# A change to a kernel

A Trainium2 kernel in raw Bass. Each change is traced through the code before it is run; then its result is given, and at the end why.

## The inputs

From the reference program:

~~~python
kernel_name = 'mk_seq_postln_d1_jaxref_r4_4be0c8'
_drawn_inputs = setup_inputs
def setup_inputs(seed: int=0):
    np.random.seed(seed)
    _w = jnp.asarray
    def _L0_attn_setup():
        import jax, jax.numpy as jnp
        import numpy as np
        D_MODEL = 256
        NHEAD = 16
        WIN = 128
        key = jax.random.key(seed)
        k0, k1, k2 = jax.random.split(key, 3)
        B, S = (4, 1024)
        x = jax.random.normal(k0, (B, S, D_MODEL), dtype=jnp.float32)
        Wqkv = jax.random.normal(k1, (D_MODEL, 3 * D_MODEL), dtype=jnp.float32) * 0.02
        bqkv = jnp.zeros((3 * D_MODEL,), dtype=jnp.float32)
        Wout = jax.random.normal(k2, (D_MODEL, D_MODEL), dtype=jnp.float32) * 0.02
        bout = jnp.zeros((D_MODEL,), dtype=jnp.float32)
        return {'x': x, 'Wqkv': Wqkv, 'bqkv': bqkv, 'Wout': Wout, 'bout': bout}
    _L0_attn_in = _L0_attn_setup()
    def _L0_ffn_setup():
        import jax, jax.numpy as jnp
        import numpy as np
        EPS = 1e-05
        def _quantize(W):
            gamma = jnp.mean(jnp.abs(W))
            return jnp.clip(jnp.round(W / (gamma + EPS)), -1.0, 1.0)
        key = jax.random.key(seed)
        k_x, k_w1, k_b1, k_w2, k_b2 = jax.random.split(key, 5)
        n_embd = 256
        d_ff = 4 * n_embd
        B, S = (4, 1024)
        bound1 = 1.0 / np.sqrt(n_embd)
        bound2 = 1.0 / np.sqrt(d_ff)
        x = jax.random.normal(k_x, (B, S, n_embd), dtype=jnp.float32)
        W1 = jax.random.uniform(k_w1, (d_ff, n_embd), jnp.float32, -bound1, bound1)
        b1 = jax.random.uniform(k_b1, (d_ff,), jnp.float32, -bound1, bound1)
        W2 = jax.random.uniform(k_w2, (n_embd, d_ff), jnp.float32, -bound2, bound2)
        b2 = jax.random.uniform(k_b2, (n_embd,), jnp.float32, -bound2, bound2)
        return {'x': x, 'W1': W1, 'b1': b1, 'W2': W2, 'b2': b2}
    _L0_ffn_in = _L0_ffn_setup()
    _d = {'L0_attn_x': _L0_attn_in['x'], 'L0_attn_Wqkv': _L0_attn_in['Wqkv'], 'L0_attn_bqkv': _L0_attn_in['bqkv'], 'L0_attn_Wout': _L0_attn_in['Wout'], 'L0_attn_bout': _L0_attn_in['bout'], 'L0_ffn_W1': _L0_ffn_in['W1'], 'L0_ffn_b1': _L0_ffn_in['b1'], 'L0_ffn_W2': _L0_ffn_in['W2'], 'L0_ffn_b2': _L0_ffn_in['b2']}
    _x0 = _d['L0_attn_x']
    _d['L0_attn_x'] = jax.random.normal(jax.random.fold_in(jax.random.key(seed), 1), (16, 512, 256), dtype=_x0.dtype)
    del _x0
    return _d
def setup_inputs(seed=0):
    import zlib
    import numpy as np
    out = dict(_drawn_inputs(seed))
    spreads = {'L0_attn_bqkv': (0.0, 0.1), 'L0_attn_bout': (0.0, 0.1)}
    factors = {'L0_attn_Wqkv': 8.0, 'L0_ffn_b1': 21.92, 'L0_ffn_b2': 64.0}
    for name, (base, spread) in spreads.items():
        noise = np.random.default_rng([zlib.crc32(name.encode()), seed]).standard_normal(out[name].shape)
        drawn = base * np.exp(spread * noise) if base else spread * noise
        out[name] = jnp.asarray(drawn.astype(out[name].dtype))
    for name, factor in factors.items():
        out[name] = (out[name] * factor).astype(out[name].dtype)
    return out
~~~

## The kernel

This version passes the check below. Parts that the changes do not touch are left out, as marked.

~~~python
from contextlib import ExitStack
import concourse.bass as bass
from concourse import mybir
F32 = mybir.dt.float32
F32R = mybir.dt.float32r
ALU = mybir.AluOpType
ACT = mybir.ActivationFunctionType
P = 128
B, S, D = 16, 512, 256
H, DH, W = 16, 16, 128
FF = 1024
NB = S // W
KC = D // P
FC = FF // P
QUADS = H // 4
TB = S // P
EPS = 1e-5
SCALE = 1.0 / 16.0
MASKED = -1e30
CONSTANTS = 10
PCOL = {1: (0, 384, 0, 384), 2: (768, 384, 128, 384), 3: (1536, 512, 256, 256), 0: (1792, 512, 0, 256)}
PW = 2560
SIDE = [
    [("qk", 0), "nmt", "pva", "pvb", ("vp", 0), "ut", ("vp", 1), ("ot", 0), ("ot", 1), ("qk", 1), ("op", 0),
     ("op", 1)],
    [("ln1", 0), ("ln1", 1), ("ln1", 2), ("qk", 2), "nmt", ("ln1", 3), "pva", "pvb", ("x1", 0), ("x1", 1),
     ("x1", 2), ("x1", 3), "ut", ("x1t", 0), ("x1t", 1), ("qk", 3), ("f1", 0, 0)],
    [("f1", 0, 1), ("xs", 0), "nmt", ("f1", 0, 2), ("xs", 1), ("f1", 0, 3), "pva", "pvb", ("f2", 0), "ut",
     ("f1", 1, 0)],
    [("f1", 1, 1), "nmt", "xr", ("ln2", 0), ("ln2", 1), ("f1", 1, 2), ("f1", 1, 3), "pva", "pvb",
     ("f2", 1), "ut", ("ln2", 2), ("ln2", 3)],
]
COST = {"qk": (3072, 6), "vp": (3072, 12), "op": (3072, 12), "ut": (1024, 4), "ot": (1024, 4), "x1t": (1024, 4),
        "nmt": (256, 1), "f1": (2560, 10), "f2": (8192, 32), "pva": (2200, 1), "pvb": (2200, 1)}
UNITS = 12
BLOCKS = ((1,), (2,), (3, 0))
N_MAX = 3
RUN = 2
RUNS_AT = (0.5, 0.92)
LAG = {"ln1": 1, "ln2": 1, "qk": 1, "ot": 1, "x1t": 0, "f1": 0, "op": 1, "ut": 0, "f2": 1}
N_SHARED = 6 - N_MAX
USES_BANK = {"pva", "ut", "qk", "ot", "op", "vp", "x1t", "f1", "f2", "nmt"}
POST = {"ot", "op", "ln1", "x1", "x1t", "f1", "f2", "ln2"}
def name_of(step):
    return step if isinstance(step, str) else step[0]
def banks():
    out, n = {}, 0
    for v in range(QUADS):
        for step in SIDE[v]:
            if name_of(step) in USES_BANK:
                out[(v, step)] = n % N_SHARED
                n += 1
        out[(v, "pvb")] = out[(v, "pva")]
    return out
NEEDS = {"ot": "ut", "op": "ot", "f1": "x1t", "f2": "f1"}
def weave():
    out = []
    for v in range(QUADS):
        total = sum(COST.get(name_of(s), (0, 0))[0] for s in SIDE[v])
        units = []
        for i in range(UNITS):
            pos = (i // RUN * RUN + RUNS_AT[0]) / UNITS * total * RUNS_AT[1]
            units += [(pos, "scores", i), (pos, "max", i)]
        at, slot = 0, []
        for s in SIDE[v]:
            cost, places = COST.get(name_of(s), (0, 0))
            slot.append([(int((pos - at) / cost * places), kind, i)
                         for pos, kind, i in units if cost and at <= pos < at + cost])
            at += cost
        out.append(slot)
    return out
BANK = banks()
WOVEN = weave()
def stages(at):
    if at is None:
        return True, True, True, True
    return 0 <= at < B, 1 <= at <= B, 0 <= at + 1 < B, 0 <= at + 2 < B
def row_of(v, step, at):
    attn, post, nxt, nxt2 = stages(at)
    name = name_of(step)
    if name in POST:
        return (-1, None) if post else None
    if name in ("qk", "vp"):
        return (1, None) if nxt else None
    if name == "xs":
        return (2, None) if nxt2 else None
    if name == "xr":
        return (0, None) if attn else None
    if name == "nmt":
        if v < 3:
            return (0, v + 1) if attn else None
        return (1, 0) if nxt else None
    if v == 0:
        return (-1, 3) if post else None
    return (0, v - 1) if attn else None
def max_quad(v, at):
    attn, _, nxt, _ = stages(at)
    if v < 2:
        return (0, v + 2) if attn else None
    return (1, v - 2) if nxt else None
def dve_order(v):
    out, late, maxima = [], [], 0
    def due(now):
        while late and late[0][0] <= now:
            out.append(("side", late.pop(0)[1]))
    for step, woven in zip(SIDE[v], WOVEN[v]):
# ... lines 107 to 109 left out
        for _, kind, i in woven:
# ... lines 111 to 114 left out
        after = late[-1][0] + 1 if late and name_of(late[-1][1]) == name_of(step) in ("ln1", "ln2") else 0
# ... lines 116 to 119 left out
def steps(eng, step):
    for at in (-2, -1, 0, 1):
        step(at, at)
    with eng.Fori(2, B - 2) as b:
        step(b, None)
    for at in (B - 2, B - 1, B):
        step(at, at)
def in_register(eng, count):
    if isinstance(count, int):
        return count
    reg = eng.alloc_register()
    eng.reg_mov(reg, count)
    return eng.snap(reg)
def postln_layer(nc, xT, x, wqkv, bqk, bv, wout, bout, w1T, b1, w2T, b2, out):
    ctx = ExitStack()
    with ctx:
        def sb(name, shape, dt=F32):
            return ctx.enter_context(nc.sbuf_tensor(name, shape, dt))
        def sem(name):
            return ctx.enter_context(nc.semaphore(name))
        WQKV = [sb("wqkv_hi", [P, KC, 3 * D], F32R), sb("wqkv_lo", [P, KC, 3 * D], F32R)]
        WOUT = [sb("wout_hi", [P, KC, D], F32R), sb("wout_lo", [P, KC, D], F32R)]
# ... lines 142 to 145 left out
        BQK = sb("bqk", [P, 4])
        BV = sb("bv_cols", [P, KC])
        BOUT = sb("bout_rep", [P, D])
        B2 = sb("b2_rep", [P, D])
        IDN = sb("identity", [P, P])
        ONES = sb("ones", [P, P])
        BAND = sb("band", [P, 3 * W])
        XRAW = sb("x_raw", [P, KC, S])
        XT = [sb("xT_hi", [P, KC, S], F32R), sb("xT_lo", [P, KC, S], F32R)]
        QK = [[sb(f"qk{j}_hi", [P, S], F32R), sb(f"qk{j}_lo", [P, S], F32R)] for j in range(4)]
        SQ = sb("q_stack", [P, 8, S], F32R)
        SK = sb("k_stack", [P, 8, S], F32R)
        VN = sb("v_next", [P, TB, D])
        VAUG = sb("v_aug", [P, QUADS, TB, 4, 32])
        PR = sb("probs", [P, 2, 2, PW])
        U = sb("u", [P, S])
        RC = sb("recip", [P, TB * 4])
        ON = sb("o_norm", [P, TB, D])
        OT = [sb("oT_hi", [P, KC, S], F32R), sb("oT_lo", [P, KC, S], F32R)]
        Y = sb("y", [P, TB, D])
        X1 = sb("x1", [P, TB, D])
        X1T = [sb("x1T_hi", [P, KC, S], F32R), sb("x1T_lo", [P, KC, S], F32R)]
        HID = [sb("hid_hi", [P, FC, S // 2], F32R), sb("hid_lo", [P, FC, S // 2], F32R)]
        RMAX = sb("rmax", [P, 4, NB])
        NMW = sb("neg_max", [P, P])
        NM = NMW[:, 0:8 * NB].rearrange("p (a g n) -> p a g n", a=2, g=4)
        NMT = sb("neg_maxT", [8 * NB, 2, W], F32R)
        ST = sb("ln_stats", [P, TB, 6])
        MV1 = sb("ln1_mv", [P, TB, 2])
        MV2 = sb("ln2_mv", [P, TB, 2])
        VE = sb("var_eps", [P, TB])
        HALF = sb("minus_half", [P, TB])
        RS1 = sb("ln1_rstd", [P, TB])
        NEG1 = sb("ln1_neg_mean", [P, TB])
        NMR1 = sb("ln1_neg_mean_rstd", [P, TB])
        RS2 = sb("ln2_rstd", [P, TB])
        ABS = sb("abs_sums", [P, 3])
        THR = sb("thresholds", [P, 4])
        def bank(name):
            return ctx.enter_context(nc.psum_tensor(name, [P, 512], F32))
        PST = [bank("st_a"), bank("st_b")]
        PMX = [bank(f"mx{i}") for i in range(N_MAX)]
        PG = [bank(f"shared{n}") for n in range(N_SHARED)]
        FLAT = "p c n -> p (c n)"
        PRF = PR[:, 1].rearrange("p g w -> p (g w)")
        HALF_W = KC * FF // 2
        WQRAW = PRF[:, 0:KC * 3 * D].rearrange("p (c n) -> p c n", c=KC)
        WORAW = PRF[:, KC * 3 * D:KC * 4 * D].rearrange("p (c n) -> p c n", c=KC)
# ... lines 194 to 197 left out
        QTMP = X1T[0][:, :, :].rearrange(FLAT)
        QUANTISED = [(1, 0), (1, 1), (0, 1), (0, 0)]
# ... lines 200 to 203 left out
        s_const = sem("constants")
# ... lines 205 to 225 left out
        s_mxf = sem("max_scores_full")
        s_mxr = sem("max_read")
        s_nmh = sem("neg_max_hi")
        s_nm = sem("neg_max_done")
        s_nmtf = sem("neg_maxT_full")
        s_nmt = sem("neg_maxT_done")
# ... lines 232 to 239 left out
        s_on = sem("o_norm_done")
        s_otf = sem("oT_full")
        s_oth = sem("oT_hi_done")
        s_otl = sem("oT_lo_done")
# ... lines 244 to 248 left out
        s_mv1 = sem("ln1_mv_done")
        s_ve = sem("var_eps_done")
        s_rs1 = sem("ln1_rstd_done")
        s_nmr = sem("neg_mean_rstd")
        s_x1 = sem("x1_done")
        s_x1tf = sem("x1T_full")
        s_x1h = sem("x1T_hi_done")
        s_x1l = sem("x1T_lo_done")
        s_x1b = sem("x1_biased")
        s_f1f = sem("ffn1_full")
        s_hh = sem("hidden_hi_done")
        s_hl = sem("hidden_lo_done")
# ... lines 261 to 269 left out
        def _(sp):
# ... lines 271 to 273 left out
            def more_weights():
                for k in range(2):
                    sp.dma_start(W1RAW[k], w1T[P * k:P * k + P]).then_inc(s_w1, 16)
                w2_place = PRF[:, W2AT:W2AT + 2 * HALF_W].rearrange("p (c n) -> p c n", c=FC)
                sp.dma_start(w2_place, w2T.rearrange("(c p) n -> p c n", p=P)).then_inc(s_w2, 16)
                sp.dma_start(WORAW, wout.rearrange("(c p) n -> p c n", p=P)).then_inc(s_wo, 16)
                sp.dma_start(B1R, b1[None, :]).then_inc(s_wo, 16)
                sp.dma_start(BOUT[:, :], bout[None, :].to_broadcast([P, D])).then_inc(s_b2, 16)
                sp.dma_start(B2[:, :], b2[None, :].to_broadcast([P, D])).then_inc(s_b2, 16)
            def stack(r, v, first):
                c, ih = v // 2, v % 2
                sp.wait_ge(s_qkh, 4 * r + 2 * c + 2)
                sp.wait_ge(s_qkl, 4 * r + 2 * c + 2)
                if not first:
                    sp.wait_ge(s_stf, 12 * (4 * r - 4 + v) + 12)
                half = slice(64 * ih, 64 * ih + 64)
                heads = slice(4 * ih, 4 * ih + 4)
                for dst, j, terms in ((SQ, 2 * c, (0, 1, 0)), (SK, 2 * c + 1, (0, 0, 1))):
                    for t, part in enumerate(terms):
                        rows = slice(64 * c + 16 * t, 64 * c + 16 * t + 16)
                        sp.dma_start(dst[rows, heads, :].bitcast(F32), QK[j][part][half, :].bitcast(F32)).then_inc(s_stk[v], 16)
            def step(b, at):
# ... lines 296 to 308 left out
                for v in range(QUADS):
# ... lines 310 to 315 left out
                    if v == 2 and attn:
                        if at == 0:
                            sp.wait_ge(s_b1, 16)
                        else:
                            sp.wait_ge(s_x1, 4 * b)
                        sp.dma_start(Y[:, :, :], x[bass.ds(b, 1)].rearrange("a (t p) d -> p (a t) d", p=P)) \
                            .then_inc(s_xr, 16)
                    q = row_of(v, "nmt", at)
                    if q is not None:
                        r, vq = b + q[0], q[1]
                        sp.wait_ge(s_nmt, 4 * r + vq + 1)
                        c, ih = vq // 2, vq % 2
                        rows = SQ[64 * c + 48:64 * c + 50, 4 * ih:4 * ih + 4, :].bitcast(F32)
                        sp.dma_start(rows.rearrange("a g (n q) -> a (g n) q", n=NB), NMT[:, vq % 2].bitcast(F32)).then_inc(s_nmin[vq], 16)
                if post:
                    store(b, 1)
            def store(b, hf):
                sp.wait_ge(s_o, 4 * (b - 1) + 2 * hf + 2)
                sp.dma_start(out[bass.ds(b - 1, 1), 256 * hf:256 * hf + 256].rearrange("a (t p) d -> p (a t) d", p=P),
                             X1[:, 2 * hf:2 * hf + 2, :]).then_inc(s_od, 16)
# ... lines 336 to 338 left out
        def _(pe):
# ... lines 340 to 342 left out
            def weight_totals():
                pe.wait_ge(s_abs, 3)
                pe.matmul(PMX[0][:, 0:2], ONES[:, :], ABS[:, 0:2], start=True, stop=False)
                pe.matmul(PMX[0][:, 0:1], ONES[:, :], ABS[:, 2:3], start=False, stop=True).then_inc(s_gam, 1)
                pe.wait_ge(s_thr, 1)
            reader = [None] * N_SHARED
            def bank_free(n, b):
                if reader[n] is not None:
                    s, per_row, count, dr = reader[n]
                    pe.wait_ge(s, per_row * (b + dr) + count)
                return PG[n]
# ... lines 354 to 368 left out
            def max_scores(r, v, i, first):
# ... lines 370 to 373 left out
                    pe.wait_ge(s_stk[v], 96 * r + 96)
                if not (first and v == 0 and i < N_MAX):
                    pe.wait_ge(s_mxr, 12 * (4 * r + v) + i - N_MAX + 1)
                for m in BLOCKS[u]:
                    _, _, k0, n = PCOL[m]
                    col = n * (m == 0)
                    mm = pe.matmul(PMX[i % N_MAX][:, col:col + n], SQ[rows, hd, W * m:W * m + W],
                                   SK[rows, hd, k0:k0 + n], start=True, stop=True)
                mm.then_inc(s_mxf, 1)
            def split3(ps, lhs, rhs, passed):
                terms = [(a, z, kc) for kc in range(KC) for a, z in ((0, 0), (1, 0), (0, 1))]
                for n, (a, z, kc) in enumerate(terms):
                    passed()
                    mm = pe.matmul(ps, lhs(a, kc), rhs(z, kc), start=(n == 0), stop=(n == len(terms) - 1))
                return mm
            def side_work(v, step, b, dr, vq, at, passed):
                name = name_of(step)
# ... lines 391 to 393 left out
                if n is not None:
                    G = PG[n] if name == "pvb" else bank_free(n, b)
# ... lines 396 to 410 left out
                elif name == "ut":
                    pe.wait_ge(s_u, 4 * r + vq + 1)
                    for t in range(TB):
                        passed()
                        mm = pe.transpose(G[:, P * t:P * t + P], U[:, P * t:P * t + P], IDN[:, :])
                    mm.then_inc(s_utf, 1)
                    reader[n] = (s_on, 4, vq + 1, dr)
                elif name == "nmt":
                    pe.wait_ge(s_nm, 4 * r + vq + 1)
                    pe.transpose(G[:, 0:W], NMW[:, :], IDN[:, :]) \
                        .then_inc(s_nmtf, 1)
                    reader[n] = (s_nmt, 4, vq + 1, dr)
                elif name == "qk":
                    j = step[1]
                    if j == 0:
# ... lines 426 to 438 left out
                    reader[n] = (s_v, 2, i + 1, dr)
                elif name == "ot":
                    i = step[1]
                    pe.wait_ge(s_on, 4 * r + 4)
                    for t in range(TB):
                        passed()
                        mm = pe.transpose(G[:, P * t:P * t + P], ON[:, t, P * i:P * i + P], IDN[:, :])
                    mm.then_inc(s_otf, 1)
                    reader[n] = (s_otl, 2, i + 1, dr)
                elif name == "op":
                    i = step[1]
                    pe.wait_ge(s_oth, 2 * r + 2)
                    pe.wait_ge(s_otl, 2 * r + 2)
                    if first and i == 0:
                        pe.wait_ge(s_wsplit_h, 2)
                        pe.wait_ge(s_wsplit_l, 2)
                    for t in (2 * i, 2 * i + 1):
                        mm = split3(G[:, D * (t % 2):D * (t % 2) + D],
                                    lambda a, kc: OT[a][:, kc, P * t:P * t + P],
                                    lambda z, kc: WOUT[z][:, kc, :], passed)
                    mm.then_inc(s_opf, 1)
                    reader[n] = (s_y, 2, i + 1, dr)
                elif name == "x1t":
                    i = step[1]
                    pe.wait_ge(s_x1, 4 * r + 4)
                    for t in range(TB):
                        passed()
                        mm = pe.transpose(G[:, P * t:P * t + P], X1[:, t, P * i:P * i + P], IDN[:, :])
                    mm.then_inc(s_x1tf, 1)
                    reader[n] = (s_x1l, 2, i + 1, dr)
                elif name == "f1":
                    hf, p = step[1], step[2]
                    pe.wait_ge(s_x1h, 2 * r + 2)
                    pe.wait_ge(s_x1l, 2 * r + 2)
                    if first and hf == 0 and p == 0:
                        pe.wait_ge(s_quant, 4)
                        pe.wait_ge(s_wsplit_h, 3)
                        pe.wait_ge(s_b1, 16)
                    for k, f in enumerate((2 * p, 2 * p + 1)):
                        ps = G[:, 256 * k:256 * k + 256]
                        passed()
                        pe.matmul(ps, B1[:, P * f:P * f + P], ONES2[:, :], start=True, stop=False)
                        for kc in range(KC):
                            for a in range(2):
                                passed()
                                mm = pe.matmul(ps, W1Q[:, kc, P * f:P * f + P],
                                               X1T[a][:, kc, 256 * hf:256 * hf + 256],
                                               start=False, stop=(kc == KC - 1 and a == 1))
                    mm.then_inc(s_f1f, 1)
                    reader[n] = (s_hl, 8, 4 * hf + p + 1, dr)
                elif name == "f2":
                    hf = step[1]
                    pe.wait_ge(s_hh, 8 * r + 4 * hf + 4)
                    pe.wait_ge(s_hl, 8 * r + 4 * hf + 4)
                    for t in range(2):
                        for f in range(FC):
                            for a in range(2):
                                passed()
                                mm = pe.matmul(G[:, D * t:D * t + D], HID[a][:, f, P * t:P * t + P],
                                               W2Q[:, f, :], start=(f == 0 and a == 0),
# ... lines 499 to 510 left out
                        def units(until):
                            for place, kind, i in woven:
                                if places[0] <= place < until:
                                    if kind == "scores" and attn:
                                        scores(b, v, i, at)
                                    elif kind == "max" and q is not None:
                                        max_scores(b + q[0], q[1], i, at == -1)
                            places[0] = until
                        def passed():
                            units(places[0] + 1)
# ... lines 521 to 530 left out
        def _(act):
            act.wait_ge(s_wq, 16)
            act.activation(WQKV[0][:, :, :], WQRAW, ACT.Identity).then_inc(s_wsplit_h, 1)
            def weight_sums(i):
                if i == 0:
                    act.wait_ge(s_w1, 32)
                    for k in range(2):
                        act.activation(W1Q[:, k, :], W1RAW[k], ACT.Abs, accum_out=ABS[:, 2 * k:2 * k + 1]) \
                            .then_inc(s_abs, 1)
                else:
                    act.wait_ge(s_w2, 16)
                    raw = PRF[:, W2AT:W2AT + 2 * HALF_W]
                    act.activation(W2Q[:, :, :].rearrange(FLAT), raw, ACT.Abs, accum_out=ABS[:, 1:2]).then_inc(s_abs, 1)
            def other_weights():
                act.wait_ge(s_wo, 32)
                act.wait_ge(s_const, CONSTANTS)
                act.activation(WOUT[0][:, :, :], WORAW, ACT.Identity).then_inc(s_wsplit_h, 1)
                act.activation(B1[0:1, :], B1R, ACT.Identity).then_inc(s_wsplit_h, 1)
            def exp(b, v, i, at):
                q = 4 * b + v
                g, u = i // 3, i % 3
                if i == 0 and not (at == 0 and v < 2):
                    act.wait_ge(s_pvf, q - 1)
                if at == 0 and v == 1 and i == 0:
                    act.wait_ge(s_wsplit_l, 3)
                    act.wait_ge(s_quant, 2)
                first, n = ((0, 384), (768, 384), (1536, 512))[u]
                lo = first + n * (g % 2)
                act.wait_ge(s_stf, 12 * q + i + 1)
                act.activation(PR[:, v % 2, g // 2, lo:lo + n], PST[i % 2][:, 0:n], ACT.Exp, scale=SCALE) \
                    .then_inc(s_exp, 1)
            def side_work(v, step, b, dr, vq, at):
# ... lines 563 to 566 left out
                G = PG[n] if n is not None else None
# ... lines 568 to 584 left out
                elif name == "vp":
# ... lines 586 to 589 left out
                    act.activation(VN[:, 2 * i:2 * i + 2, :].rearrange("p t d -> p (t d)"), G[:, :],
                                   ACT.Identity).then_inc(s_v, 1)
                elif name == "nmt":
                    q = 4 * r + vq
                    act.wait_ge(s_nmtf, q + 1)
                    if not (first and vq < 2):
                        act.wait_ge(s_nmin[(vq + 2) % 4], 16 * r + (0 if vq < 2 else 16))
                    act.activation(NMT[:, vq % 2], G[0:8 * NB, 0:W], ACT.Identity).then_inc(s_nmt, 1)
                elif name == "pvb":
                    q = 4 * r + vq
                    act.wait_ge(s_pvf, q + 1)
                    if not (first and vq == 0):
                        act.wait_ge(s_utf, q)
                    act.activation(U[:, :], G[:, :], ACT.Identity).then_inc(s_u, 1)
                elif name == "ot":
                    i = step[1]
                    act.wait_ge(s_otf, 2 * r + i + 1)
                    if not first:
                        act.wait_ge(s_opf, 2 * r)
                    act.activation(OT[0][:, i, :], G[:, :], ACT.Identity, bias=BV[:, i:i + 1]).then_inc(s_oth, 1)
                elif name == "x1" and step[1] % 2 == 0:
                    t = step[1]
                    act.wait_ge(s_nmr, 2 * r + 2)
                    if not first:
                        act.wait_ge(s_od, 32 * r)
                    act.activation(X1[:, t, :], Y[:, t, :], ACT.Identity, bias=NMR1[:, t:t + 1],
                                   scale=RS1[:, t:t + 1]).then_inc(s_x1, 1)
                elif name == "x1t":
                    i = step[1]
                    act.wait_ge(s_x1tf, 2 * r + i + 1)
                    if not first:
                        act.wait_ge(s_f1f, 8 * r)
                    act.activation(X1T[0][:, i, :], G[:, :], ACT.Identity).then_inc(s_x1h, 1)
                elif name == "f1":
                    hf, p = step[1], step[2]
# ... lines 625 to 627 left out
                    act.activation(HID[0][:, 2 * p:2 * p + 2, :].rearrange("p f t -> p (f t)"), G[:, :],
                                   ACT.Relu).then_inc(s_hh, 1)
            def step(b, at):
                attn = stages(at)[0]
                for v in range(QUADS):
                    if at == -1 and v == 0:
                        weight_sums(0)
                    for k, (step, woven) in enumerate(zip(SIDE[v], WOVEN[v])):
                        if at == -1 and v == 0 and k == 1:
                            weight_sums(1)
                            other_weights()
                        for _, kind, i in woven:
                            if kind == "scores" and attn:
                                exp(b, v, i, at)
                        row = row_of(v, step, at)
                        if row is not None:
                            side_work(v, step, b, *row, at)
            steps(act, step)
        @block.vector
        def _(dve):
            dve.memset(ONES[:, :], 1.0).then_inc(s_const, 1)
            dve.memset(VAUG[:, :, :, :, :], 1.0).then_inc(s_const, 1)
            dve.memset(NMW[:, :], 0.0).then_inc(s_const, 1)
            dve.wait_ge(s_wsplit_h, 1)
            dve.tensor_tensor(WQKV[1][:, :, :], WQRAW, WQKV[0][:, :, :].bitcast(F32), ALU.subtract) \
                .then_inc(s_wsplit_l, 1)
            def other_weights():
                dve.wait_ge(s_wsplit_h, 3)
                dve.tensor_tensor(WOUT[1][:, :, :], WORAW, WOUT[0][:, :, :].bitcast(F32), ALU.subtract) \
                    .then_inc(s_wsplit_l, 1)
                dve.tensor_tensor(Y[0:1, :, :].rearrange("p t d -> p (t d)"), B1R, B1[0:1, :].bitcast(F32),
                                  ALU.subtract).then_inc(s_wsplit_l, 1)
            def thresholds():
                dve.wait_ge(s_gam, 1)
                dve.tensor_scalar(THR[:, 0:2], PMX[0][:, 0:2], 1.0 / (D * FF), EPS, ALU.mult, ALU.add) \
                    .then_inc(s_dconst, 1)
                dve.wait_ge(s_dconst, 1)
                dve.tensor_scalar(THR[:, 2:4], THR[:, 0:2], -0.5, None, ALU.mult).then_inc(s_dconst, 1)
                dve.wait_ge(s_dconst, 2)
                dve.tensor_scalar(THR[:, 0:2], THR[:, 0:2], 0.5, None, ALU.mult).then_inc(s_thr, 1)
            def quantise(n):
                i, k = QUANTISED[n]
                raw = (W1RAW, W2RAW)[i][k]
                ternary = (W1Q, W2Q)[i][:, :, :].rearrange(FLAT)[:, HALF_W * k:HALF_W * (k + 1)]
                dve.wait_ge(s_thr, 1)
                if n > 0:
                    dve.wait_ge(s_quant, n)
                dve.tensor_scalar(QTMP, raw, THR[:, 2 + i:3 + i], None, ALU.is_lt).then_inc(s_dconst, 1)
                dve.wait_ge(s_dconst, 3 + n)
                dve.scalar_tensor_tensor(ternary, raw, THR[:, i:i + 1], QTMP.bitcast(F32), ALU.is_gt,
                                         ALU.subtract).then_inc(s_quant, 1)
# ... lines 679 to 693 left out
            def neg_max(r, v, first):
                q = 4 * r + v
                dve.wait_ge(s_mxr, 12 * q + 12)
                if not (first and v == 0):
                    dve.wait_ge(s_nmtf, q)
                dve.tensor_scalar(NM[:, 0].bitcast(F32R), RMAX[:, :, :], -1.0, None, ALU.mult) \
                    .then_inc(s_nmh, 1)
                dve.wait_ge(s_nmh, q + 1)
                dve.scalar_tensor_tensor(NM[:, 1], RMAX[:, :, :], -1.0, NM[:, 0], ALU.mult,
                                         ALU.subtract).then_inc(s_nm, 1)
            def side_work(v, step, b, dr, vq, at):
# ... lines 705 to 708 left out
                G = PG[n] if n is not None else None
# ... lines 710 to 733 left out
                elif name == "ot":
                    i = step[1]
                    dve.wait_ge(s_oth, 2 * r + i + 1)
                    dve.scalar_tensor_tensor(OT[1][:, i, :], G[:, :], BV[:, i:i + 1], OT[0][:, i, :].bitcast(F32),
                                             ALU.add, ALU.subtract) \
                        .then_inc(s_otl, 1)
                elif name == "op":
                    i = step[1]
# ... lines 742 to 746 left out
                elif name == "ln1":
                    if not first:
                        dve.wait_ge(s_mv2, 4 * r)
                        dve.wait_ge(s_x1, 4 * r)
                    t = step[1]
                    dve.wait_ge(s_y, 2 * r + 1 + t // 2)
                    dve.bn_stats(ST[:, t, :], Y[:, t, :]).then_inc(s_st1, 1)
                    for t in {0: (), 3: (2, 3)}.get(t, (t - 1,)):
                        count = in_register(dve, 4 * r + 1 + t)
                        dve.wait_ge(s_const, CONSTANTS)
                        dve.wait_ge(s_st1, count)
                        dve.bn_aggr(MV1[:, t, :], ST[:, t, :]).then_inc(s_mv1, 1)
                elif name == "x1" and step[1] % 2 == 1:
                    t = step[1]
                    dve.wait_ge(s_rs1, r + 1)
                    if not first:
                        dve.wait_ge(s_od, 32 * r)
                    dve.tensor_scalar(X1[:, t, :], Y[:, t, :], MV1[:, t, 0:1], RS1[:, t:t + 1],
                                      ALU.subtract, ALU.mult).then_inc(s_x1, 1)
                elif name == "x1t":
                    i = step[1]
                    dve.wait_ge(s_x1h, 2 * r + i + 1)
                    dve.tensor_tensor(X1T[1][:, i, :], G[:, :], X1T[0][:, i, :].bitcast(F32), ALU.subtract) \
                        .then_inc(s_x1l, 1)
                elif name == "f1":
                    hf, p = step[1], step[2]
                    dve.wait_ge(s_hh, 8 * r + 4 * hf + p + 1)
                    pair = [h[:, 2 * p:2 * p + 2, :].rearrange("p f t -> p (f t)") for h in HID]
                    dve.scalar_tensor_tensor(pair[1], G[:, :], 0.0, pair[0].bitcast(F32), ALU.max,
# ... lines 776 to 822 left out
        def _(pool):
# ... lines 824 to 852 left out
            def v_in_place(r, v, first):
                count = in_register(pool, 4 * (r - 1) + v + 1)
                made = in_register(pool, 2 * r + 2)
                pool.wait_ge(s_const, CONSTANTS)
                pool.wait_ge(s_v, made)
                if not first:
                    pool.wait_ge(s_pvf, count)
                pool.tensor_copy(VAUG[:, v, :, :, 0:DH],
                                 VN[:, :, 64 * v:64 * v + 64].rearrange("p t (g d) -> p t g d", g=4)) \
                    .then_inc(s_va, 1)
            def side_work(v, step, b, dr, vq, at):
                name = name_of(step)
                r = b + dr
                first = at is not None and at + dr == 0
                if step == ("xs", 1) and not first:
                    pool.wait_ge(s_xh, 2 * r + 2)
                    pool.tensor_tensor(XT[1][:, :, :], XRAW[:, :, :], XT[0][:, :, :].bitcast(F32),
                                       ALU.subtract).then_inc(s_xl, 1)
                elif name == "xr":
                    pool.wait_ge(s_xr, 16 * r + 16)
                    if first:
                        pool.wait_ge(s_b2, 32)
                    pool.tensor_tensor(Y[:, :, :], Y[:, :, :], BOUT[:, None, :].to_broadcast([P, TB, D]),
                                       ALU.add).then_inc(s_xrb, 1)
                elif step == ("ln1", 3):
                    count = in_register(pool, 4 * r + 4)
                    pool.wait_ge(s_const, CONSTANTS)
                    pool.wait_ge(s_mv1, count)
                    pool.tensor_scalar(VE[:, :], MV1[:, :, 1], 1.0, EPS, ALU.mult, ALU.add).then_inc(s_ve, 1)
                    pool.wait_ge(s_ve, 3 * r + 1)
                    pool.tensor_tensor(RS1[:, :], VE[:, :], HALF[:, :], ALU.pow).then_inc(s_rs1, 1)
                    pool.tensor_scalar(NEG1[:, :], MV1[:, :, 0], -1.0, None, ALU.mult).then_inc(s_nmr, 1)
                    pool.wait_ge(s_rs1, r + 1)
                    pool.wait_ge(s_nmr, 2 * r + 1)
                    pool.tensor_tensor(NMR1[:, :], NEG1[:, :], RS1[:, :], ALU.mult).then_inc(s_nmr, 1)
                elif name == "x1t" and step[1] == 1:
                    pool.wait_ge(s_x1tf, 2 * r + 2)
                    pool.tensor_tensor(X1[:, :, :], X1[:, :, :], B2[:, None, :].to_broadcast([P, TB, D]),
                                       ALU.add).then_inc(s_x1b, 1)
                elif name == "ln2" and step[1] % 2 == 1:
                    hf = step[1] // 2
                    two = slice(2 * hf, 2 * hf + 2)
                    count = in_register(pool, 4 * r + 2 * hf + 2)
                    pool.wait_ge(s_const, CONSTANTS)
                    pool.wait_ge(s_mv2, count)
                    pool.tensor_scalar(VE[:, two], MV2[:, two, 1], 1.0, EPS, ALU.mult, ALU.add).then_inc(s_ve, 1)
                    pool.wait_ge(s_ve, 3 * r + 2 + hf)
                    pool.tensor_tensor(RS2[:, two], VE[:, two], HALF[:, two], ALU.pow).then_inc(s_rs2, 1)
                    if at == B:
                        return
                    count = in_register(pool, 2 * r + hf + 1)
                    pool.wait_ge(s_const, CONSTANTS)
                    pool.wait_ge(s_rs2, count)
                    for t in (2 * hf, 2 * hf + 1):
                        pool.tensor_scalar(X1[:, t, :], X1[:, t, :], MV2[:, t, 0:1], RS2[:, t:t + 1],
                                           ALU.subtract, ALU.mult).then_inc(s_o, 1)
            def step(b, at):
                attn = stages(at)[0]
# ... lines 911 to 925 left out
def kernel(L0_attn_x, L0_attn_Wqkv, L0_attn_bqkv, L0_attn_Wout, L0_attn_bout, L0_ffn_W1, L0_ffn_b1,
# ... lines 927 to 948 left out
    aps = {n: nc.dram_tensor(f"in_{n}", a.shape, mybir.dt.from_np(a.dtype), kind="ExternalInput").ap()
           for n, a in arrays.items()}
    out = nc.dram_tensor("out", (B, S, D), F32, kind="ExternalOutput").ap()
# ... lines 952 to 955 left out
~~~

## The check

Each version is built for the chip and then run in the instruction-level simulator with its race detector on. The run must end, and the outputs must be finite and agree with the reference within bounds. A version can fail by a data race, a semaphore race, a deadlock, NaN or inf, wrong values, a read of memory that it has not written, or a refusal by the build. The simulator fills memory that was never written with NaN and refuses most reads of bytes that still belong to an earlier tile.

## Change 1, to the kernel above

~~~diff
--- before.py
+++ after.py
@@ -21,10 +21,10 @@
 PCOL = {1: (0, 384, 0, 384), 2: (768, 384, 128, 384), 3: (1536, 512, 256, 256), 0: (1792, 512, 0, 256)}
 PW = 2560
 SIDE = [
-    [("qk", 0), "nmt", "pva", "pvb", ("vp", 0), "ut", ("vp", 1), ("ot", 0), ("ot", 1), ("qk", 1), ("op", 0),
-     ("op", 1)],
-    [("ln1", 0), ("ln1", 1), ("ln1", 2), ("qk", 2), "nmt", ("ln1", 3), "pva", "pvb", ("x1", 0), ("x1", 1),
-     ("x1", 2), ("x1", 3), "ut", ("x1t", 0), ("x1t", 1), ("qk", 3), ("f1", 0, 0)],
+    [("qk", 0), "nmt", ("ot", 0), "pva", "pvb", ("vp", 0), "ut", ("vp", 1), ("ot", 1), ("qk", 1), ("op", 0), ("ln1", 0),
+     ("ln1", 1), ("op", 1)],
+    [("ln1", 2), ("ln1", 3), ("qk", 2), "nmt", "pva", "pvb", ("x1", 0), ("x1", 1), ("x1", 2), ("x1", 3), ("qk", 3),
+     "ut", ("x1t", 0), ("x1t", 1), ("f1", 0, 0)],
     [("f1", 0, 1), ("xs", 0), "nmt", ("f1", 0, 2), ("xs", 1), ("f1", 0, 3), "pva", "pvb", ("f2", 0), "ut",
      ("f1", 1, 0)],
     [("f1", 1, 1), "nmt", "xr", ("ln2", 0), ("ln2", 1), ("f1", 1, 2), ("f1", 1, 3), "pva", "pvb",
@@ -39,7 +39,7 @@
 RUNS_AT = (0.5, 0.92)
 LAG = {"ln1": 1, "ln2": 1, "qk": 1, "ot": 1, "x1t": 0, "f1": 0, "op": 1, "ut": 0, "f2": 1}
 N_SHARED = 6 - N_MAX
-USES_BANK = {"pva", "ut", "qk", "ot", "op", "vp", "x1t", "f1", "f2", "nmt"}
+USES_BANK = {"pva", "ut", "qk", "ot", "op", "vp", "x1t", "f1", "f2"}
 POST = {"ot", "op", "ln1", "x1", "x1t", "f1", "f2", "ln2"}
 def name_of(step):
     return step if isinstance(step, str) else step[0]
@@ -71,6 +71,10 @@
     return out
 BANK = banks()
 WOVEN = weave()
+def units_before(v, step, kind):
+    return sum(k == kind for woven in WOVEN[v][:SIDE[v].index(step)] for _, k, _ in woven)
+NMT_AT = [units_before(v, "nmt", "max") for v in range(QUADS)]
+assert max(NMT_AT) < UNITS
 def stages(at):
     if at is None:
         return True, True, True, True
@@ -249,8 +253,10 @@
         s_mv1 = sem("ln1_mv_done")
         s_ve = sem("var_eps_done")
         s_rs1 = sem("ln1_rstd_done")
+        s_neg = sem("ln1_neg_mean_done")
         s_nmr = sem("neg_mean_rstd")
-        s_x1 = sem("x1_done")
+        s_x1a = sem("x1_done_by_act")
+        s_x1d = sem("x1_done_by_dve")
         s_x1tf = sem("x1T_full")
         s_x1h = sem("x1T_hi_done")
         s_x1l = sem("x1T_lo_done")
@@ -317,7 +323,8 @@
                         if at == 0:
                             sp.wait_ge(s_b1, 16)
                         else:
-                            sp.wait_ge(s_x1, 4 * b)
+                            sp.wait_ge(s_x1a, 2 * b)
+                            sp.wait_ge(s_x1d, 2 * b)
                         sp.dma_start(Y[:, :, :], x[bass.ds(b, 1)].rearrange("a (t p) d -> p (a t) d", p=P)) \
                             .then_inc(s_xr, 16)
                     q = row_of(v, "nmt", at)
@@ -374,16 +381,20 @@
                     pe.wait_ge(s_stk[v], 96 * r + 96)
                 if not (first and v == 0 and i < N_MAX):
                     pe.wait_ge(s_mxr, 12 * (4 * r + v) + i - N_MAX + 1)
+                if i == NMT_AT[(v + 2) % 4] and not (first and v == 0):
+                    pe.wait_ge(s_nmt, 4 * r + v)
                 for m in BLOCKS[u]:
                     _, _, k0, n = PCOL[m]
                     col = n * (m == 0)
                     mm = pe.matmul(PMX[i % N_MAX][:, col:col + n], SQ[rows, hd, W * m:W * m + W],
                                    SK[rows, hd, k0:k0 + n], start=True, stop=True)
                 mm.then_inc(s_mxf, 1)
-            def split3(ps, lhs, rhs, passed):
+            def split3(ps, lhs, rhs, passed, chunk=None):
                 terms = [(a, z, kc) for kc in range(KC) for a, z in ((0, 0), (1, 0), (0, 1))]
                 for n, (a, z, kc) in enumerate(terms):
                     passed()
+                    if chunk is not None and n % 3 == 0:
+                        chunk(kc)
                     mm = pe.matmul(ps, lhs(a, kc), rhs(z, kc), start=(n == 0), stop=(n == len(terms) - 1))
                 return mm
             def side_work(v, step, b, dr, vq, at, passed):
@@ -416,10 +427,11 @@
                     mm.then_inc(s_utf, 1)
                     reader[n] = (s_on, 4, vq + 1, dr)
                 elif name == "nmt":
-                    pe.wait_ge(s_nm, 4 * r + vq + 1)
-                    pe.transpose(G[:, 0:W], NMW[:, :], IDN[:, :]) \
-                        .then_inc(s_nmtf, 1)
-                    reader[n] = (s_nmt, 4, vq + 1, dr)
+                    q, i = 4 * r + vq, NMT_AT[v]
+                    pe.wait_ge(s_nm, q + 1)
+                    if i >= N_MAX and max_quad(v, at) is not None:
+                        pe.wait_ge(s_mxr, 12 * (q + 1) + i - N_MAX + 1)
+                    pe.transpose(PMX[i % N_MAX][:, 0:W], NMW[:, :], IDN[:, :]).then_inc(s_nmtf, 1)
                 elif name == "qk":
                     j = step[1]
                     if j == 0:
@@ -439,7 +451,7 @@
                     reader[n] = (s_v, 2, i + 1, dr)
                 elif name == "ot":
                     i = step[1]
-                    pe.wait_ge(s_on, 4 * r + 4)
+                    pe.wait_ge(s_on, 4 * r + 2 * i + 2)
                     for t in range(TB):
                         passed()
                         mm = pe.transpose(G[:, P * t:P * t + P], ON[:, t, P * i:P * i + P], IDN[:, :])
@@ -447,29 +459,29 @@
                     reader[n] = (s_otl, 2, i + 1, dr)
                 elif name == "op":
                     i = step[1]
-                    pe.wait_ge(s_oth, 2 * r + 2)
-                    pe.wait_ge(s_otl, 2 * r + 2)
                     if first and i == 0:
                         pe.wait_ge(s_wsplit_h, 2)
                         pe.wait_ge(s_wsplit_l, 2)
+                    def oT_half(kc):
+                        pe.wait_ge(s_oth, 2 * r + kc + 1)
+                        pe.wait_ge(s_otl, 2 * r + kc + 1)
                     for t in (2 * i, 2 * i + 1):
                         mm = split3(G[:, D * (t % 2):D * (t % 2) + D],
                                     lambda a, kc: OT[a][:, kc, P * t:P * t + P],
-                                    lambda z, kc: WOUT[z][:, kc, :], passed)
+                                    lambda z, kc: WOUT[z][:, kc, :], passed, oT_half if t == 0 else None)
                     mm.then_inc(s_opf, 1)
                     reader[n] = (s_y, 2, i + 1, dr)
                 elif name == "x1t":
                     i = step[1]
-                    pe.wait_ge(s_x1, 4 * r + 4)
                     for t in range(TB):
                         passed()
+                        if i == 0:
+                            pe.wait_ge((s_x1a, s_x1d)[t % 2], 2 * r + 1 + t // 2)
                         mm = pe.transpose(G[:, P * t:P * t + P], X1[:, t, P * i:P * i + P], IDN[:, :])
                     mm.then_inc(s_x1tf, 1)
                     reader[n] = (s_x1l, 2, i + 1, dr)
                 elif name == "f1":
                     hf, p = step[1], step[2]
-                    pe.wait_ge(s_x1h, 2 * r + 2)
-                    pe.wait_ge(s_x1l, 2 * r + 2)
                     if first and hf == 0 and p == 0:
                         pe.wait_ge(s_quant, 4)
                         pe.wait_ge(s_wsplit_h, 3)
@@ -479,6 +491,9 @@
                         passed()
                         pe.matmul(ps, B1[:, P * f:P * f + P], ONES2[:, :], start=True, stop=False)
                         for kc in range(KC):
+                            if hf == 0 and p == 0 and k == 0:
+                                pe.wait_ge(s_x1h, 2 * r + kc + 1)
+                                pe.wait_ge(s_x1l, 2 * r + kc + 1)
                             for a in range(2):
                                 passed()
                                 mm = pe.matmul(ps, W1Q[:, kc, P * f:P * f + P],
@@ -488,10 +503,11 @@
                     reader[n] = (s_hl, 8, 4 * hf + p + 1, dr)
                 elif name == "f2":
                     hf = step[1]
-                    pe.wait_ge(s_hh, 8 * r + 4 * hf + 4)
-                    pe.wait_ge(s_hl, 8 * r + 4 * hf + 4)
                     for t in range(2):
                         for f in range(FC):
+                            if t == 0 and f % 2 == 0:
+                                pe.wait_ge(s_hh, 8 * r + 4 * hf + f // 2 + 1)
+                                pe.wait_ge(s_hl, 8 * r + 4 * hf + f // 2 + 1)
                             for a in range(2):
                                 passed()
                                 mm = pe.matmul(G[:, D * t:D * t + D], HID[a][:, f, P * t:P * t + P],
@@ -594,7 +610,7 @@
                     act.wait_ge(s_nmtf, q + 1)
                     if not (first and vq < 2):
                         act.wait_ge(s_nmin[(vq + 2) % 4], 16 * r + (0 if vq < 2 else 16))
-                    act.activation(NMT[:, vq % 2], G[0:8 * NB, 0:W], ACT.Identity).then_inc(s_nmt, 1)
+                    act.activation(NMT[:, vq % 2], PMX[NMT_AT[v] % N_MAX][0:8 * NB, 0:W], ACT.Identity).then_inc(s_nmt, 1)
                 elif name == "pvb":
                     q = 4 * r + vq
                     act.wait_ge(s_pvf, q + 1)
@@ -609,11 +625,11 @@
                     act.activation(OT[0][:, i, :], G[:, :], ACT.Identity, bias=BV[:, i:i + 1]).then_inc(s_oth, 1)
                 elif name == "x1" and step[1] % 2 == 0:
                     t = step[1]
-                    act.wait_ge(s_nmr, 2 * r + 2)
+                    act.wait_ge(s_nmr, 2 * r + t // 2 + 1)
                     if not first:
                         act.wait_ge(s_od, 32 * r)
                     act.activation(X1[:, t, :], Y[:, t, :], ACT.Identity, bias=NMR1[:, t:t + 1],
-                                   scale=RS1[:, t:t + 1]).then_inc(s_x1, 1)
+                                   scale=RS1[:, t:t + 1]).then_inc(s_x1a, 1)
                 elif name == "x1t":
                     i = step[1]
                     act.wait_ge(s_x1tf, 2 * r + i + 1)
@@ -636,11 +652,14 @@
                         if at == -1 and v == 0 and k == 1:
                             weight_sums(1)
                             other_weights()
+                        row = row_of(v, step, at)
+                        before = name_of(step) in ("nmt", "pvb")
+                        if row is not None and before:
+                            side_work(v, step, b, *row, at)
                         for _, kind, i in woven:
                             if kind == "scores" and attn:
                                 exp(b, v, i, at)
-                        row = row_of(v, step, at)
-                        if row is not None:
+                        if row is not None and not before:
                             side_work(v, step, b, *row, at)
             steps(act, step)
         @block.vector
@@ -747,22 +766,23 @@
                 elif name == "ln1":
                     if not first:
                         dve.wait_ge(s_mv2, 4 * r)
-                        dve.wait_ge(s_x1, 4 * r)
+                        dve.wait_ge(s_x1a, 2 * r)
+                        dve.wait_ge(s_x1d, 2 * r)
                     t = step[1]
                     dve.wait_ge(s_y, 2 * r + 1 + t // 2)
                     dve.bn_stats(ST[:, t, :], Y[:, t, :]).then_inc(s_st1, 1)
-                    for t in {0: (), 3: (2, 3)}.get(t, (t - 1,)):
+                    for t in ((t - 1, t) if t % 2 else ()):
                         count = in_register(dve, 4 * r + 1 + t)
                         dve.wait_ge(s_const, CONSTANTS)
                         dve.wait_ge(s_st1, count)
                         dve.bn_aggr(MV1[:, t, :], ST[:, t, :]).then_inc(s_mv1, 1)
                 elif name == "x1" and step[1] % 2 == 1:
                     t = step[1]
-                    dve.wait_ge(s_rs1, r + 1)
+                    dve.wait_ge(s_rs1, 2 * r + t // 2 + 1)
                     if not first:
                         dve.wait_ge(s_od, 32 * r)
                     dve.tensor_scalar(X1[:, t, :], Y[:, t, :], MV1[:, t, 0:1], RS1[:, t:t + 1],
-                                      ALU.subtract, ALU.mult).then_inc(s_x1, 1)
+                                      ALU.subtract, ALU.mult).then_inc(s_x1d, 1)
                 elif name == "x1t":
                     i = step[1]
                     dve.wait_ge(s_x1h, 2 * r + i + 1)
@@ -874,17 +894,21 @@
                         pool.wait_ge(s_b2, 32)
                     pool.tensor_tensor(Y[:, :, :], Y[:, :, :], BOUT[:, None, :].to_broadcast([P, TB, D]),
                                        ALU.add).then_inc(s_xrb, 1)
-                elif step == ("ln1", 3):
-                    count = in_register(pool, 4 * r + 4)
+                elif name == "ln1" and step[1] % 2 == 1:
+                    hf = step[1] // 2
+                    two = slice(2 * hf, 2 * hf + 2)
+                    count = in_register(pool, 4 * r + 2 * hf + 2)
                     pool.wait_ge(s_const, CONSTANTS)
                     pool.wait_ge(s_mv1, count)
-                    pool.tensor_scalar(VE[:, :], MV1[:, :, 1], 1.0, EPS, ALU.mult, ALU.add).then_inc(s_ve, 1)
-                    pool.wait_ge(s_ve, 3 * r + 1)
-                    pool.tensor_tensor(RS1[:, :], VE[:, :], HALF[:, :], ALU.pow).then_inc(s_rs1, 1)
-                    pool.tensor_scalar(NEG1[:, :], MV1[:, :, 0], -1.0, None, ALU.mult).then_inc(s_nmr, 1)
-                    pool.wait_ge(s_rs1, r + 1)
-                    pool.wait_ge(s_nmr, 2 * r + 1)
-                    pool.tensor_tensor(NMR1[:, :], NEG1[:, :], RS1[:, :], ALU.mult).then_inc(s_nmr, 1)
+                    pool.tensor_scalar(VE[:, two], MV1[:, two, 1], 1.0, EPS, ALU.mult, ALU.add).then_inc(s_ve, 1)
+                    pool.tensor_scalar(NEG1[:, two], MV1[:, two, 0], -1.0, None, ALU.mult).then_inc(s_neg, 1)
+                    pool.wait_ge(s_ve, 4 * r + 1 + hf)
+                    pool.tensor_tensor(RS1[:, two], VE[:, two], HALF[:, two], ALU.pow).then_inc(s_rs1, 1)
+                    count = in_register(pool, 2 * r + hf + 1)
+                    pool.wait_ge(s_const, CONSTANTS)
+                    pool.wait_ge(s_neg, count)
+                    pool.wait_ge(s_rs1, 2 * r + hf + 1)
+                    pool.tensor_tensor(NMR1[:, two], NEG1[:, two], RS1[:, two], ALU.mult).then_inc(s_nmr, 1)
                 elif name == "x1t" and step[1] == 1:
                     pool.wait_ge(s_x1tf, 2 * r + 2)
                     pool.tensor_tensor(X1[:, :, :], X1[:, :, :], B2[:, None, :].to_broadcast([P, TB, D]),
@@ -896,7 +920,7 @@
                     pool.wait_ge(s_const, CONSTANTS)
                     pool.wait_ge(s_mv2, count)
                     pool.tensor_scalar(VE[:, two], MV2[:, two, 1], 1.0, EPS, ALU.mult, ALU.add).then_inc(s_ve, 1)
-                    pool.wait_ge(s_ve, 3 * r + 2 + hf)
+                    pool.wait_ge(s_ve, 4 * r + 3 + hf)
                     pool.tensor_tensor(RS2[:, two], VE[:, two], HALF[:, two], ALU.pow).then_inc(s_rs2, 1)
                     if at == B:
                         return
~~~

### Trace

1. The diff, hunk by hunk.
   - SIDE: `("ot", 0)` moves before `pva`; `ln1` 0 and 1 go into v=0; `qk` 3 moves before `ut` in v=1.
   - USES_BANK: loses `nmt`, so the PG bank numbers change.
   - `NMT_AT` is new: an index into PMX for each v.
   - Semaphores: `s_neg` is new, and `s_x1` splits into `s_x1a` and `s_x1d`. Waits in SP, PE and DVE follow.
   - PE `max_scores`: new wait on `s_nmt`. `split3`: optional `chunk`.
   - PE `nmt`: writes PMX. `ot`, `op`, `x1t`, `f1`, `f2`: finer waits.
   - ACT: `nmt` reads PMX, `x1` waits on half counts, and `nmt`/`pvb` come before the woven exps.
   - DVE: `ln1` aggregates in pairs; `x1` waits on half counts.
   - Pool: `ln1` runs in halves; the `s_ve` formula is 4 per row.

2. Weave positions by hand, `pos = (i // RUN * RUN + 0.5)/12 * total * 0.92`.
   - v=0: total 26160. Units 0,1 fall in `qk` 0; 2,3 in `pva`; 4,5 in `vp` 0; 6,7 in `vp` 1; 8,9 in `qk` 1; 10,11 in `op` 0.
   - v=1: total 16432, positions 630, 3149, 5669, 8189, 10708, 13228. Units 0,1 fall in `qk` 2; 2,3 in `nmt` (3072 to 3328); 4,5 in `pvb`; 6 to 9 in `qk` 3 (7728 to 10800); 10,11 in `("x1t", 1)` (12848 to 13872, place 1).
   - v=2 and v=3: units 0,1 fall in the leading `f1`, none in `nmt`.
   - `units_before` excludes the step's own units, so `NMT_AT` is [2,2,2,2] and `assert max(NMT_AT) < UNITS` holds.

3. Does the transpose into `PMX[2]` overwrite scores not yet reduced? The last user is unit 11 of quad q (11 % 3 = 2). PE first waits `s_nm >= q + 1`; `neg_max` waits `s_mxr, 12 * q + 12` before it produces that. Units 0 and 1 of quad q+1 sit in PMX[0] and PMX[1]. The branch `i >= N_MAX` is false for 2, and none of the later units has been issued. The bank is free.

4. Does unit 2 of the next quad overwrite the transpose before ACT reads it? At side v, `nmt` has quad v+1 and the maxima have quad v+2, so `pe.wait_ge(s_nmt, 4 * r + v)` asks for q_nmt + 1. At side 2 the maxima are (b+1, 0), needing 4(b+1), while `nmt` is 4b+3: equal. First trip, at=-1: side 2 has no `nmt`, and `not (first and v == 0)` skips; side 3 asks for 1, given by quad 0. At B-1, sides 2 and 3 have no maxima; side 2's transpose still follows `s_nm`. The read is ordered before the overwrite, so no PSUM conflict either.

5. Can v=1 hang, since units 2,3 lie inside `nmt`? The PE `nmt` branch calls no `passed()`, so those units do not come from inside it. Unit 2 waits for ACT's copy. ACT now runs `side_work` for `nmt` first (`before`), so it does not wait for exp of score 3, issued behind max 2. The issue of leftover units after `side_work` is in omitted lines; the printed branch fits.

6. `ot` 0 early: PE waits `4 * r + 2 * i + 2`. Columns 0..127 of ON are quads 0 and 1; quad 1's `ut` runs at side 2 of the previous iteration, so 4r+2 is reachable. `ot` 1 asks 4r+4, after quad 3's `ut`. ACT's write of OT still waits `s_opf, 2 * r`.

7. `op`: `oT_half` runs for t=0 at n=0 (kc=0) and n=3 (kc=1), waiting both `s_oth` and `s_otl` at 2r+1 and 2r+2. Later matmuls, t=1 and `op` 1 follow on the same PE after these waits. DVE's `ot` 1 has lag 1 at maxima 8; max 8 is issued in `qk` 1, ahead of `op` 0. No cycle there.

8. `x1t`: t=0..3 wait s_x1a 2r+1, s_x1d 2r+1, s_x1a 2r+2, s_x1d 2r+2, matching ACT's even and DVE's odd tiles. Each semaphore has one incrementing engine, so an out-of-order sum cannot satisfy it. `f1` (0,0), k=0 waits kc+1 for both halves before any other use. `f2` waits `8*r + 4*hf + f//2 + 1`; f=0,2,4,6 gives 1..4, one per hidden pair. All closed by PE program order after the wait.

9. `ln1` in halves. DVE t=1 aggregates 0,1; t=3 aggregates 2,3; counts 4r+1..4r+4. Pool waits 4r+2 and 4r+4. `s_ve`: `ln1` makes 4r+1, 4r+2 and `ln2` 4r+3, 4r+4, which are the four waits. `s_rs1`, `s_neg` and `s_nmr` each make two per row. `NMR1` waits both sources. ACT t=0 and t=2 want `s_nmr` 2r+1 and 2r+2; DVE wants `s_rs1` the same. The next row's overwrites of RS1, NMR1, NEG1 and MV1 come after DVE's waits on `s_x1a` and `s_x1d` at 2r, which cover their readers. Operands are SBUF for Pool, so no PSUM rule applies.

10. SP's reload of Y waits 2b on both new semaphores; rows 0..b-1 give 2b each. At b=0 it takes the `s_b1` path. All visible users of `s_x1` are renamed.

11. Banks: v=0 has ten users, v=1 seven, v=2 seven, v=3 six, 30 in total, so the cycle of 3 wraps evenly. In v=1: `qk` 2 = 1, `pva` = 2, `qk` 3 = 0, `ut` = 1, `x1t` 0 = 2, `x1t` 1 = 0, `f1` = 1.
    Can `x1t` 1 hang on bank 0? It calls `bank_free` before any `passed()`, and waits for `qk` 3's reader. On DVE, `LAG["qk"]` is 1. If lag counts maxima, `qk` 3, placed at maxima 10, is due after max 10, which PE issues inside `x1t` 1. That would be a cycle, unless `dve_order` releases late steps earlier. `NEEDS` has no printed use, and three lines of `dve_order` run before the woven loop; a release for a needed step or bank could stand there, but they are left out. The printed lines establish neither the cycle nor its absence.

12. Other bank reuse: `vp` 0 follows `qk` 0, due by max 2 in `pva`; `op` 1 follows `ot` 1; `qk` 2 follows `qk` 1, due by max 10 in `op` 0. v=1's `qk` 3 takes `op` 1's bank, in an earlier side. These make progress.

13. Pool's blocking on `s_mv1` in v=0 needs `op` 0 and DVE's late work only; `pva` of v=0 precedes it. Pool takes three more `in_register` values than before in the loop; the Trainium skill does not say how many registers there are.

14. Weighing: every printed semaphore count agrees on first, middle and last trips. The riskiest new access is the `nmt` transpose into `PMX[2]`, closed by `s_nm` before it and by `pe.wait_ge(s_nmt, 4 * r + v)` after it. The residual danger is a hang at `x1t` 1 on bank 0, resting on unseen `dve_order` lines. The forecast is a pass, with deadlock as the main alternative.

Verdict before the run: it passes the check (chance of passing: 66 in 100).

### Result

The version passed the check. It also gave the right result on a Trainium2 chip.

## Why change 1 passed

A near version failed with a data race:

~~~text
PsumBankConflict: PSUM bank conflict (core 0): DVE READ(mx0) and the earlier PE WRITE(mx0) both use PSUM bank 2, partitions 0-31, and nothing orders them: the earlier instruction is PE instruction #69 and engine DVE is only synchronized with PE instructions through #67.
Prior Instruction I-496 :  PE Matmult wait:S[neg_max_done]>=1 out=[dt.float32@mx0_set+384:[[512, 128], [1, 128]]] in=[dt.float32@identity_set:[[128, 128], [1, 128]], dt.float32@neg_max_set:[[128, 128], [1, 128]]] start_tensor_calc=True stop_tensor_calc=True is_transpose=True tile_size=(128, 128) tile_position=(0, 0)  update:S[neg_maxT_full]++1
[cut]
~~~

From that version to this one:

~~~diff
--- before.py
+++ after.py
@@ -72,4 +72,8 @@
 BANK = banks()
 WOVEN = weave()
+def units_before(v, step, kind):
+    return sum(k == kind for woven in WOVEN[v][:SIDE[v].index(step)] for _, k, _ in woven)
+NMT_AT = [units_before(v, "nmt", "max") for v in range(QUADS)]
+assert max(NMT_AT) < UNITS
 def stages(at):
     if at is None:
@@ -187,5 +191,4 @@
         PMX = [bank(f"mx{i}") for i in range(N_MAX)]
         PG = [bank(f"shared{n}") for n in range(N_SHARED)]
-        PNM = PMX[0][:, 3 * W:4 * W]
         FLAT = "p c n -> p (c n)"
         PRF = PR[:, 1].rearrange("p g w -> p (g w)")
@@ -379,4 +382,6 @@
                 if not (first and v == 0 and i < N_MAX):
                     pe.wait_ge(s_mxr, 12 * (4 * r + v) + i - N_MAX + 1)
+                if i == NMT_AT[(v + 2) % 4] and not (first and v == 0):
+                    pe.wait_ge(s_nmt, 4 * r + v)
                 for m in BLOCKS[u]:
                     _, _, k0, n = PCOL[m]
@@ -423,9 +428,9 @@
                     reader[n] = (s_on, 4, vq + 1, dr)
                 elif name == "nmt":
-                    q = 4 * r + vq
+                    q, i = 4 * r + vq, NMT_AT[v]
                     pe.wait_ge(s_nm, q + 1)
-                    if not (first and vq == 0):
-                        pe.wait_ge(s_nmt, q)
-                    pe.transpose(PNM, NMW[:, :], IDN[:, :]).then_inc(s_nmtf, 1)
+                    if i >= N_MAX and max_quad(v, at) is not None:
+                        pe.wait_ge(s_mxr, 12 * (q + 1) + i - N_MAX + 1)
+                    pe.transpose(PMX[i % N_MAX][:, 0:W], NMW[:, :], IDN[:, :]).then_inc(s_nmtf, 1)
                 elif name == "qk":
                     j = step[1]
@@ -606,5 +611,5 @@
                     if not (first and vq < 2):
                         act.wait_ge(s_nmin[(vq + 2) % 4], 16 * r + (0 if vq < 2 else 16))
-                    act.activation(NMT[:, vq % 2], PNM[0:8 * NB, :], ACT.Identity).then_inc(s_nmt, 1)
+                    act.activation(NMT[:, vq % 2], PMX[NMT_AT[v] % N_MAX][0:8 * NB, 0:W], ACT.Identity).then_inc(s_nmt, 1)
                 elif name == "pvb":
                     q = 4 * r + vq
@@ -648,9 +653,12 @@
                             weight_sums(1)
                             other_weights()
+                        row = row_of(v, step, at)
+                        before = name_of(step) in ("nmt", "pvb")
+                        if row is not None and before:
+                            side_work(v, step, b, *row, at)
                         for _, kind, i in woven:
                             if kind == "scores" and attn:
                                 exp(b, v, i, at)
-                        row = row_of(v, step, at)
-                        if row is not None:
+                        if row is not None and not before:
                             side_work(v, step, b, *row, at)
             steps(act, step)
~~~

The easiest break is the placement of the `nmt` transpose, which now shares a bank with the maxima instead of having a `PG` bank. The near version wrote it to `PNM = PMX[0][:, 3 * W:4 * W]`, which is the `mx0_set+384` in the message. DVE was reading `mx0`, likely for unit 0 of the next quad, while PE wrote other columns of that bank. The transpose in the message waits on `s_nm` alone, since `if not (first and vq == 0)` skips the `s_nmt` wait for quad 0, and that wait did not order the read.

The rule comes from the message, and the Trainium skill's PSUM page agrees: two engines must not use one bank and quadrant at once, even at disjoint columns.

Here `NMT_AT` recounts to [2, 2, 2, 2], so `PMX[i % N_MAX]` is bank 2. Unit 11 used it last, and `neg_max` waits `12 * q + 12` before raising `s_nm`. Of the next quad, only units 0 and 1 (banks 0 and 1) have been issued by then. Unit 2 waits `pe.wait_ge(s_nmt, 4 * r + v)`, so ACT's copy ends first.

On side 1, units 2 and 3 are woven into `nmt`. With ACT's old order, exp 3 would come before that copy, and PE issues score 3 after the max 2 that waits for it. The `before` branch avoids that cycle (not run).

The trace in hindsight. Steps 3 and 4 decided it: bank 2 is fully reduced before the transpose, and unit 2 waits for ACT's copy. Step 5 also found why ACT must copy before the woven exps. The recount confirms `NMT_AT` of 2 on all four sides, totals 26160 and 16432, 30 bank users, and three more register values.

Steps 7, 11 and 12 rested on a guessed lag rule in the left-out `dve_order`. Step 5 relied on left-out code for issuing leftover units. The result settles the doubt of step 11, no hang at `x1t` 1, and that of step 13, the registers sufficed. It does not show which left-out line releases `qk` 3.

To carry over. When a transpose is moved into a bank that rotating matmul outputs use, check by bank, not by columns: the last reader must finish before it, and the bank's next writer must wait for its copy. Then check that the copying engine's order cannot hold that copy behind work that waits for it.
